# A change to a kernel

A Trainium2 kernel in raw Bass. Each change is traced through the code before it is run; then its result is given, and at the end why.

## The inputs

The reference program's inputs, by name, type and shape:

~~~text
x: float32 [32, 128, 128]
fside_Bx1x1024x16_0: float32 [32, 1, 128, 16]
cond_1024: float32 [32, 128]
L0_cond_W: float32 [128, 128]
L0_cond_fc_bias: float32 [128]
L0_attn_c: float32 [16, 64, 8]
L0_attn_Wq: float32 [128, 128]
L0_attn_bq: float32 [128]
L0_attn_Wk: float32 [128, 128]
L0_attn_bk: float32 [128]
L0_attn_Wv: float32 [128, 128]
L0_attn_bv: float32 [128]
L0_attn_Wo: float32 [128, 128]
L0_attn_bo: float32 [128]
L0_attn_rel_table: float32 [127, 16]
L0_cond2_W: float32 [128, 256]
L0_cond2_b: float32 [128]
L0_cond2_alpha: float32 [128]
L0_ffn_Wg: float32 [8, 128]
L0_ffn_ln_scale: float32 [8, 128]
L0_ffn_ln_bias: float32 [8, 128]
L0_ffn_W1: float32 [8, 128, 32]
L0_ffn_b1: float32 [8, 32]
L0_ffn_W2: float32 [8, 32, 128]
L0_ffn_b2: float32 [8, 128]
L1_cond_Wx: float32 [128, 512]
L1_cond_Wh: float32 [128, 512]
L1_cond_b: float32 [512]
L1_attn_omega: float32 [64, 64]
L1_attn_wq: float32 [1024, 128]
L1_attn_wk: float32 [1024, 128]
L1_attn_wv: float32 [1024, 128]
L1_attn_wo: float32 [128, 1024]
L1_attn_bo: float32 [128]
L1_cond2_Wx: float32 [128, 512]
L1_cond2_Wh: float32 [128, 512]
L1_cond2_b: float32 [512]
L1_ffn_Wr: float32 [128, 16]
L1_ffn_br: float32 [16]
L1_ffn_W1: float32 [16, 128, 128]
L1_ffn_b1: float32 [16, 128]
L1_ffn_g1: float32 [16, 128]
L1_ffn_be1: float32 [16, 128]
L1_ffn_W2: float32 [16, 128, 128]
L1_ffn_b2: float32 [16, 128]
L2_cond_Wx: float32 [128, 512]
L2_cond_Wh: float32 [128, 512]
L2_cond_b: float32 [512]
L2_attn_W_q: float32 [128, 128]
L2_attn_W_dkv: float32 [128, 32]
L2_attn_W_uk: float32 [32, 128]
L2_attn_W_uv: float32 [32, 128]
L2_attn_W_o: float32 [128, 128]
L2_attn_ln_gamma: float32 [32]
L2_attn_ln_beta: float32 [32]
L2_cond2_W_z: float32 [128, 128]
L2_cond2_U_z: float32 [128, 128]
L2_cond2_C_z: float32 [128, 128]
L2_cond2_b_z: float32 [128]
L2_cond2_W_r: float32 [128, 128]
L2_cond2_U_r: float32 [128, 128]
L2_cond2_C_r: float32 [128, 128]
L2_cond2_b_r: float32 [128]
L2_cond2_W: float32 [128, 128]
L2_cond2_U: float32 [128, 128]
L2_cond2_C: float32 [128, 128]
L2_cond2_b: float32 [128]
L2_ffn_ew: float32 [6, 3]
L2_ffn_act_w: float32 [6]
L2_ffn_We: float32 [20, 128, 128]
L2_ffn_be: float32 [20, 128]
L2_ffn_Wq: float32 [6, 128, 128]
L2_ffn_Wk: float32 [6, 128, 128]
L2_ffn_Wv: float32 [6, 128, 128]
L2_ffn_Wo: float32 [6, 128, 128]
L2_ffn_ln_g: float32 [128]
L2_ffn_ln_b: float32 [128]
L3_cond_weight: float32 [128, 128]
L3_attn_Wq: float32 [128, 128]
L3_attn_Wk: float32 [128, 128]
L3_attn_Wv: float32 [128, 128]
L3_attn_Wo: float32 [128, 128]
L3_cond2_router_W: float32 [256, 8]
L3_cond2_router_bias: float32 [8]
L3_cond2_w1: float32 [128, 256]
L3_cond2_w3: float32 [128, 256]
L3_cond2_w2: float32 [256, 128]
L3_cond2_W1e: float32 [8, 128, 128]
L3_cond2_W2e: float32 [8, 128, 128]
L3_ffn_Wp: float32 [128, 128]
L3_ffn_sim_matrix: float32 [8, 128]
L3_ffn_temperature: float32 []
L3_ffn_W1: float32 [8, 128, 512]
L3_ffn_b1: float32 [8, 512]
L3_ffn_W2: float32 [8, 512, 128]
L3_ffn_b2: float32 [8, 128]
~~~

## The kernel

This version passes the check below. Parts that the changes do not touch are left out, as marked.

~~~python
import math
from contextlib import ExitStack, contextmanager
import numpy as np
import concourse.bass as bass
from concourse import mybir
F32 = mybir.dt.float32
ALU = mybir.AluOpType
ACT = mybir.ActivationFunctionType
AX_X = mybir.AxisListType.X
P = 128
NB = 32
NTOK = NB * P
BANK = 512
CHUNK = 512
# ... lines 15 to 50 left out
class Core:
    def __init__(self, nc, ctx):
# ... lines 53 to 57 left out
        self.gates = ctx.enter_context(nc.sbuf_tensor("gates", [P, NB * 16], F32))
        self.ctile = ctx.enter_context(nc.sbuf_tensor("constants", [P, WIDTH["const"]], F32))
        self.ps = ctx.enter_context(nc.psum_tensor("banks", [P, 8, BANK], F32))
# ... lines 61 to 63 left out
        self.const = View(self.ctile, "const")
    def gate(self, ne):
# ... lines 66 to 69 left out
def stage_scope(nc):
    before = nc.snapshot_sems()
# ... lines 72 to 82 left out
def past(eng, sem, value):
    if not isinstance(value, int) or value > 0:
        eng.wait_ge(sem, value)
def tok(t, n):
    return bass.ds(t, n)
def low_rank_stage(core, dram, rel):
    nc, w, ps = core.nc, core.pack(0), core.ps
    with stage_scope(nc) as ctx:
        sb = lambda name, shape: ctx.enter_context(nc.sbuf_tensor("lr_" + name, shape, F32))
        sem = lambda name: nc.alloc_semaphore("lr_" + name)
# ... lines 93 to 95 left out
        left = sb("left", [P, 2, P])
        split = sem("split")
# ... lines 98 to 104 left out
            sp.dma_start(core.ctile[:, :], dram["const"]).then_inc(core.loaded["const"], 16)
# ... lines 106 to 108 left out
        def _(pool):
            pool.memset(core.fill[:, :], 0.0).then_inc(core.filled, 1)
            pool.wait_ge(core.loaded["f"], 16)
            def copy(b, p, first):
                if not first:
                    pool.wait_ge(gram_done, b - 1)
                pool.tensor_copy(factor[:, p, :], core.b[0:16, tok(b * P, P)]).then_inc(factor_ready, 1)
# ... lines 116 to 140 left out
        def _(dve):
# ... lines 142 to 150 left out
            def split_bias(h):
                done = h * 4
                whole = w("relT").rearrange("p (h q) -> p h q", q=P)[:, tok(h, 1), :]
                parts = [rel[:, k, :].rearrange("p (h q) -> p h q", q=P)[:, tok(h, 1), :] for k in range(3)]
                first, second = left[:, 0, :].unsqueeze(1), left[:, 1, :].unsqueeze(1)
                past(dve, split, done)
                dve.tensor_copy(parts[0], whole).then_inc(split, 1)
                dve.wait_ge(split, done + 1)
                dve.tensor_tensor(first, whole, parts[0], ALU.subtract).then_inc(split, 1)
                dve.wait_ge(split, done + 2)
                dve.tensor_copy(parts[1], first).then_inc(split, 1)
                dve.wait_ge(split, done + 3)
                dve.tensor_tensor(second, first, parts[1], ALU.subtract).then_inc(split, 1)
                dve.wait_ge(split, done + 4)
# ... lines 165 to 173 left out
        def _(act):
            act.wait_ge(shift_ready, 1)
            with act.Fori(0, NB // 2) as i:
                for p in range(2):
                    b = i * 2 + p
                    act.wait_ge(y_done, b + 1)
                    act.activation(core.a[:, tok(b * P, P)], ps[:, 2 + p, 0:P], ACT.Gelu,
                                   bias=shift[:, tok(b, 1)]).then_inc(gelu_done, 1)
def attention_stage(core, name, steps, unroll, heads, cfg, next_load=None):
    nc, ps, const = core.nc, core.ps, core.const
    dh = P // heads
    per = 32 // dh
    batches = 4 // per
# ... lines 187 to 194 stand in the diff
        km = sb("k_masked", [P, 2, per, nt])
# ... lines 196 to 210 stand in the diff
        bufs = cfg(nc, ctx, s, name, qt, km, ot)
        added = bufs.get("added")
        free = s["bank_read"] if added is not None else s["max_ready"]
# ... lines 214 to 239 left out
        @block.sync
        def _(sp):
            if next_load is not None:
# ... lines 243 to 249 stand in the diff
            pool.wait_ge(s["zero_ready"], 1)
            for p in range(4):
# ... lines 252 to 278 stand in the diff
                bias = bufs.get("bias")
                if bias is not None:
                    for g in range(4):
                        bias(pe, ps[:, g, :].rearrange("p (t j) -> p t j", t=4))
                for bb in range(batches):
                    for g in range(4):
                        rows = slice(32 * g, 32 * g + 32)
                        last = pe.matmul(ps[:, g, bb * per * P:(bb + 1) * per * P].rearrange("p (t j) -> p t j", t=per),
                                         qt[rows, p, bb * P:(bb + 1) * P], km[rows, p, :, bb * P:(bb + 1) * P],
# ... lines 288 to 297 stand in the diff
                bias = bufs.get("bias_turned")
                if bias is not None:
                    for g in range(4):
                        bias(pe, ps[:, KEYS + g, :].rearrange("p (t j) -> p t j", t=4), g)
                for t in range(4):
                    for g in range(4):
                        rows, bb, r = slice(32 * g, 32 * g + 32), t // per, t % per
# ... lines 305 to 315 stand in the diff
                    for g in range(4):
                        rows = slice(32 * g, 32 * g + 32)
                        last = pe.matmul(ps[:, KEYS + g, t * P:(t + 1) * P], pick[rows, t, :], tm[rows, :], start=False,
# ... lines 319 to 329 stand in the diff
                                     vt[:, st.m % 4, slot(g, t), :], pt[:, g, t * P:(t + 1) * P], start=(g == 0),
# ... lines 331 to 375 stand in the diff
        def _(act):
            bufs["start"](act)
            act.wait_ge(s["ones_ready"], 1)
            def exps(st, g):
                act.wait_ge(s["turned_done"], st.n * 4 + (g + 1))
                past(act, s["pv_done"], st.n)
                act.activation(pt[:, g, :], ps[:, KEYS + g, :], ACT.Exp).then_inc(s["exp_done"], 1)
            def turned_back(st):
                act.wait_ge(s["back_done"], st.n + 1)
                past(act, s["out_done"], st.n)
                act.activation(ot[:, :], ps[:, BACK, 0:nt], ACT.Identity, bias=bufs["bv"](st.m)).then_inc(
                    s["ot_ready"], 1)
            def context(st):
                act.wait_ge(s["pv_done"], st.n + 1)
                past(act, s["ct_done"], st.n)
                act.activation(cx[:, :], ps[:, CTX, 0:regions * P], ACT.Copy).then_inc(s["cx_ready"], 1)
            def value(st):
                act.wait_ge(s["v_done"], st.n + 1)
                past(act, s["pv_done"], st.n - 3)
                cuts = own_columns(st.m % 4, 0, dh)
                if batches == 1:
                    src = ps[:, V, 0:nt].rearrange("p (b a c) -> p a b c", a=2, c=4 * dh)
                    for a in range(2):
                        last = act.activation(cuts[a].rearrange("p (b t) d -> p b t d", b=2), src[:, a].rearrange(
                            "p b (t d) -> p b t d", d=dh), ACT.Copy)
                else:
                    last = act.activation(cuts[0], ps[:, V, 0:nt].rearrange("p (h d) -> p h d", d=dh), ACT.Copy)
                last.then_inc(s["v_ready"], 1)
# ... lines 404 to 429 stand in the diff
                bank = ps[:, g, :].rearrange("p (t j) -> p t j", t=4)
# ... lines 431 to 438 stand in the diff
                past(dve, s["context_ready"], n)
                turned = ps[:, CT, 0:regions * P]
                sums, scale = by_tile(turned, dh, dh + 1), rs[:, :].rearrange(
                    "p (h g c) -> p h g c", g=2 if batches == 1 else 1, c=1)
                dve.reciprocal(scale, sums).then_inc(s["scale_ready"], 1)
                dve.wait_ge(s["scale_ready"], n + 1)
                past(dve, s["back_done"], n)
                if batches == 1:
                    dve.tensor_tensor(o[:, :].rearrange("p (h g d) -> p h g d", g=2, d=dh), by_tile(turned, 0, dh),
                                      scale.broadcast_to([P, 8, 2, dh]), ALU.mult).then_inc(s["context_ready"], 1)
                else:
                    tiles = turned.rearrange("p (g b r c) -> p g b r c", g=4, b=2, r=2)[:, :, :, :, 0:dh]
                    over = rs[:, :].rearrange("p (g b r) -> p g b r", g=4, b=2).unsqueeze(4)
                    dve.tensor_tensor(o[:, :].rearrange("p (b g r d) -> p g b r d", b=2, g=4, r=2), tiles,
                                      over.broadcast_to([P, 4, 2, 2, dh]), ALU.mult).then_inc(s["context_ready"], 1)
            def body(a, m, c, t):
                if m is not None:
                    for g in range(4):
# ... lines 457 to 467 stand in the diff
    with_bias = rel is not None
    def cfg(nc, ctx, s, name, qt, km, ot):
        src = ctx.enter_context(nc.sbuf_tensor(f"{name}_src", [P, 2, P], F32))
        zero = None if with_bias else ctx.enter_context(nc.sbuf_tensor(f"{name}_zero", [P, 1], F32))
        if with_bias:
            summed = ctx.enter_context(nc.sbuf_tensor(f"{name}_biased", [P, 2, BANK], F32))
            ident16 = ctx.enter_context(nc.sbuf_tensor(f"{name}_ident16", [P, P], mybir.dt.bfloat16))
        def start(eng):
            wait_pack(eng, core, k)
            if eng is nc.vector:
                if with_bias:
                    eng.tensor_copy(ident16[:, :], const("ident")).then_inc(s["own"], 1)
# ... lines 480 to 482 left out
        def pool(pool, st):
            n, m = st.n, st.m
            past(pool, s["v_done"], n - 1)
            pool.tensor_copy(src[:, m % 2, :], core.a[:, tok(n * P, P)]).then_inc(s["source_ready"], 1)
# ... lines 487 to 498 left out
        def act_q(act, st, bank):
            n, m = st.n, st.m
            act.wait_ge(s["k_ready"], n + 1)
            act.activation(qt[:, m % 2, :], ps[:, bank, 0:P], ACT.Identity, bias=bq).then_inc(s["q_ready"], 1)
        def dve_k(dve, st, bank, head_mask):
            n, m = st.n, st.m
            dve.wait_ge(s["qk_done"], n + 1)
            dve.scalar_tensor_tensor(out=km[:, m % 2, :, :], in0=ps[:, bank, P:2 * P].unsqueeze(1).broadcast_to([P, 4, P]),
                                     scalar=bk, in1=head_mask.unsqueeze(2).broadcast_to([P, 4, P]),
                                     op0=ALU.add, op1=ALU.mult).then_inc(s["k_ready"], 1)
# ... lines 509 to 530 left out
AHEAD = 4
UNROLL_T = 8
def layer0_attention(core, dram):
    with ExitStack() as ctx:
        rel = ctx.enter_context(core.nc.sbuf_tensor("rel_parts", [P, 3, 16 * P], mybir.dt.bfloat16))
# ... lines 536 to 547 left out
def in_group(bank, k, gates=1):
# ... lines 549 to 551 left out
    for _ in range(n):
        pe.matmul(core.ps[:, FILL, :], core.fill[:, 0:P], core.fill[:, :], start=True, stop=True)
def lstm_stage(core, name, k, next_load=None):
    nc, w, ps, const = core.nc, core.pack(k), core.ps, core.const
    PLACE = [(0, 0), (0, 1), (2, 0), (0, 2)]
    WIDE = AHEAD * NB
    with stage_scope(nc) as ctx:
        sb = lambda n, shape: ctx.enter_context(nc.sbuf_tensor(f"{name}_{n}", shape, F32))
        sem = lambda n: nc.alloc_semaphore(f"{name}_{n}")
# ... lines 561 to 567 left out
        z_done, o_done, sig_ready, cand_ready, o_ready, c_ready, tc_ready, h_ready, parts, c_set = map(
# ... lines 569 to 606 left out
        def _(act):
            def step(t, k):
                bank = k // AHEAD % 2
                act.wait_ge(z_done, t + 1)
                gates = in_group(ps[:, bank, :], k, 3)
                act.activation(sig[:, :, :], gates[:, 0:2, :], ACT.Sigmoid).then_inc(sig_ready, 1)
                act.activation(cand[:, :].unsqueeze(1), gates[:, 2:3, :], ACT.Tanh).then_inc(cand_ready, 1)
# ... lines 614 to 619 left out
        def _(dve):
            dve.memset(c[:, :], 0.0).then_inc(c_set, 1)
            dve.wait_ge(c_set, 1)
            def step(t, k):
                dve.wait_ge(sig_ready, t + 1)
                past(dve, c_ready, t)
                dve.tensor_tensor(fc[:, :], c[:, :], sig[:, 1, :], ALU.mult).then_inc(parts, 1)
                dve.wait_ge(cand_ready, t + 1)
                dve.tensor_tensor(ic[:, :], cand[:, :], sig[:, 0, :], ALU.mult).then_inc(parts, 1)
                dve.wait_ge(parts, t * 2 + 2)
# ... lines 630 to 652 left out
def lstm_experts_lstm_stage(core, dram):
    nc, ps, const = core.nc, core.ps, core.const
    packs = [core.pack(4), core.pack(3)]
    w = core.pack(3)
    NE, NQ = 16, 4
    HID, UNIT, TURNED, OUTPUT, SUM, TOTAL, LOGITS, GTURN, ROUTE = 18, 19, 20, 21, 22, 26, 5, 24, 18
    HBANK, TURN, OUT = 4, 6, 7
    RSRC, HSRC, GSRC = 4, 16, 20
    NEWTON, ROUTING = 12, 15
    FOLD, FOLD_BIAS = (0, 2, 4, 5), 7
    I32 = mybir.dt.int32
    B16 = mybir.dt.bfloat16
    gates = core.gate(NE)
    with stage_scope(nc) as ctx:
        sb = lambda n, shape, t=F32: ctx.enter_context(nc.sbuf_tensor(f"wave_{n}", shape, t))
        sem = lambda n: nc.alloc_semaphore("wave_" + n)
# ... lines 669 to 671 left out
        bias_w = sb("bias_parts", [96, 2, P], B16)
        bias_left = sb("bias_left", [4, 2, 2, P])
        bias_half = sb("bias_half", [4, 2, P], B16)
        pick = sb("gate_pick", [96, 4, AHEAD, NB], B16)
        w1 = sb("w1_centred", [P, NE * P])
# ... lines 677 to 687 stand in the diff
        sq = sb("square", [P, 2, 4, P + 1])
        var, half_var, inv, part = (sb(n, [P, 2, 4]) for n in ("variance", "half_variance", "inverse", "part"))
        shifted = sb("variance_shifted", [P, 2, 4], I32)
        newton_const = sb("newton_constants", [P, 2, 4])
        u = sb("units", [P, 2, BANK])
        ht = sb("hidden_turned", [P, 2, BANK])
# ... lines 694 to 700 stand in the diff
            "router_ready", "g_ready",
            "logits_done", "lg_ready", "route", "dist_ready", "dist_tanh", "gates_ready", "gt_done", "gt_ready",
            "h_done", "square_ready", "summed", "eps_ready", "const_ready", "shift_ready", "guess_ready", "newton",
# ... lines 704 to 721 left out
        def time_of(st, j, offset=0):
# ... lines 723 to 727 left out
        def _(pool):
# ... lines 729 to 737 left out
                pool.tensor_copy(src[:, m, :].rearrange("p (t b) -> p t b", t=AHEAD),
                                 positions(core.a, tile * 4, AHEAD)).then_inc(s["source_ready"], 1)
            def tile_gates(tile, m, group):
# ... lines 741 to 747 stand in the diff
                pool.wait_ge(s["guess_ready"], n + 1)
                past(pool, s["newton"], at)
                pool.tensor_tensor(hv, v, newton_const[:, 0, :], ALU.mult).then_inc(s["newton"], 1)
# ... lines 751 to 791 left out
        def _(pe):
# ... lines 793 to 825 left out
            def fold(st):
# ... lines 827 to 832 left out
                if st.c == 4:
                    pe.matmul(ps[:, FOLD_BIAS, 0:NE], const("center"), w("b1"), start=True, stop=True).then_inc(
                        s["fold_done"], 1)
                if st.c == 7:
                    pe.wait_ge(s["split"], 6)
# ... lines 838 to 844 left out
            def logits(st, tile):
                pe.wait_ge(s["router_ready"], tile + 1)
                past(pe, s["gelu_ready"], st.s(-TURNED))
                pe.matmul(ps[:, TURN, 0:NE], router_src[:, (st.c - LOGITS) // 4 % 2, :], w("Wr"), start=True, stop=True).then_inc(
                    s["logits_done"], 1)
# ... lines 850 to 863 stand in the diff
                if q == 0:
                    pe.wait_ge(s["source_ready"], tile + 1)
                past(pe, s["unit_ready"], n - 1)
                bank = HBANK + q % 2
                pe.matmul(ps[:, bank, :], ones[:, :], b1_rows[:, q * CHUNK:(q + 1) * CHUNK], start=True, stop=False,
# ... lines 869 to 871 left out
            def output(n, q, stored):
                pe.wait_ge(s["gelu_ready"], n + 1)
                past(pe, s["y_added"], n)
                if stored is not None:
                    pe.wait_ge(s["stored"], stored + 1)
                for j in range(4):
                    last = pe.matmul(ps[:, OUT, j * P:(j + 1) * P], ht[:, q % 2, j * P:(j + 1) * P],
                                     w("W2", (4 * q + j) * P, P), start=True, stop=True)
                last.then_inc(s["y_done"], 1)
            def turn(n, q, scored, turned):
# ... lines 882 to 885 left out
                if turned is not None:
                    pe.wait_ge(s["gt_ready"], turned + 1)
# ... lines 888 to 920 left out
        def _(act):
# ... lines 922 to 941 left out
                act.wait_ge(s["c_ready"], st.s(1))
                act.activation(tc[:, lo:hi, :], c2[:, lo:hi, :], ACT.Tanh, scale=0.5).then_inc(s["tc_ready"], 1)
            def gates_kept(st, tile):
# ... lines 945 to 951 stand in the diff
            def body(st, known):
                js = running(st, known)
# ... lines 954 to 970 left out
        def _(dve):
            def prepare(j, k):
# ... lines 973 to 976 left out
                dve.tensor_scalar(v("b", rows=3), v("b", rows=3), 0.5, None, ALU.mult).then_inc(s["halved"], 1)
                dve.wait_ge(s["halved"], done + 3)
                at = 0 if j == 1 else 5
                split = lambda ins: ins.then_inc(s["bias_split"], 1)
# ... lines 981 to 986 left out
                split(dve.tensor_tensor(bias_left[:, 1, j, :], bias_left[:, 0, j, :], bias_half[:, j, :],
                                        ALU.subtract))
                split(dve.tensor_copy(bias_w[32:36, j, :], bias_half[:, j, :]))
                dve.wait_ge(s["bias_split"], at + 5)
                dve.tensor_copy(bias_w[64:68, j, :], bias_left[:, 1, j, :]).then_inc(s["bias_ready"], 1)
            dve.memset(bias_w[:, :, :], 0.0).then_inc(s["c_set"], 1)
            dve.memset(pick[:, :, :, :], 0.0).then_inc(s["c_set"], 1)
# ... lines 994 to 1000 stand in the diff
                    "p (g b) -> p g b", g=4).unsqueeze(2).broadcast_to([4, 4, AHEAD, NB])).then_inc(s["bias_ready"], 1)
            prepare(1, 3)
            def fold(st):
                if st.c < NQ:
                    q = st.c
                    dve.wait_ge(s["fold_done"], q + 1)
                    dve.tensor_copy(w1[:, q * CHUNK:(q + 1) * CHUNK], ps[:, FOLD[q], :]).then_inc(s["folded"], 1)
                if st.c == 4:
                    dve.wait_ge(s["fold_done"], NQ + 1)
                    dve.tensor_copy(b1_left[:, 0, :], ps[:, FOLD_BIAS, 0:NE]).then_inc(s["folded"], 1)
                    dve.wait_ge(s["folded"], NQ + 1)
                    link = Chain(dve, s["split"])
                    left = [b1_left[:, 0, :], b1_left[:, 1, :], b1_left[:, 0, :]]
                    for part_ in range(3):
                        link(dve.tensor_copy(b1_half[:, part_, :], left[part_]))
                        if part_ < 2:
                            link(dve.tensor_tensor(left[part_ + 1], left[part_], b1_half[:, part_, :], ALU.subtract))
                    link(dve.tensor_copy(b1_parts[:, :, :], b1_half[:, :, :]))
# ... lines 1019 to 1025 stand in the diff
            def cell(st, lo, hi):
                dve.wait_ge(s["th_ready"], st.s(1))
                past(dve, s["c_ready"], st.s())
                dve.scalar_tensor_tensor(out=fc[:, lo:hi, :], in0=th[:, lo:hi, 1, :], scalar=1.0, in1=c2[:, lo:hi, :],
                                         op0=ALU.add, op1=ALU.mult).then_inc(s["parts"], 1)
                dve.scalar_tensor_tensor(out=ic[:, lo:hi, :], in0=th[:, lo:hi, 0, :], scalar=1.0,
                                         in1=th[:, lo:hi, 3, :], op0=ALU.add, op1=ALU.mult).then_inc(s["parts"], 1)
                dve.wait_ge(s["parts"], st.s(1) * 2)
# ... lines 1034 to 1064 left out
            def route_second(group):
                pick_best(work[:, :, :], m2, hot2, group, 6)
                past(dve, s["gates_ready"], group)
                dve.tensor_tensor(dist[:, :], m1[:, :], m2[:, :], ALU.subtract).then_inc(s["dist_ready"], 1)
            def route_gates(group):
# ... lines 1070 to 1074 left out
                dve.tensor_scalar(gates[:, tok(group * 4, 4), :], hot1[:, :, :], 0.5, None, ALU.mult).then_inc(
                    s["gates_ready"], 1)
            def sums(n, q):
                dve.wait_ge(s["square_ready"], n + 1)
                past(dve, s["inv_ready"], n - 1)
                dve.tensor_reduce(var[:, q % 2, :], sq[:, q % 2, :, :], AX_X, ALU.add).then_inc(s["summed"], 1)
# ... lines 1081 to 1088 left out
            def units(n, q):
                dve.wait_ge(s["inv_ready"], n + 1)
                past(dve, s["turn_done"], n - 1)
                dve.tensor_tensor(u[:, q % 2, :].rearrange("p (e j) -> p e j", e=4),
                                  ps[:, HBANK + q % 2, :].rearrange("p (e j) -> p e j", e=4),
                                  inv[:, q % 2, :].unsqueeze(2).broadcast_to([P, 4, P]), ALU.mult).then_inc(
                    s["unit_ready"], 1)
            def add(st, n, tile, q):
# ... lines 1097 to 1099 left out
                    dve.wait_ge(s["g_ready"], tile + 1)
                    past(dve, s["sum_ready"], tile - 1)
                past(dve, s["y_added"], n)
                for j in range(4):
                    e = 4 * q + j
                    y, gate = ps[:, OUT, j * P:(j + 1) * P], g[:, m, e:e + 1]
# ... lines 1106 to 1144 left out
def leaky_stage(core, next_load=None):
    nc, w, ps, const = core.nc, core.pack(1), core.ps, core.const
    with stage_scope(nc) as ctx:
        sb = lambda n, shape: ctx.enter_context(nc.sbuf_tensor(f"leaky_{n}", shape, F32))
        sem = lambda n: nc.alloc_semaphore(f"leaky_{n}")
        gate = sb("gate", [P, 1, NB])
# ... lines 1151 to 1203 left out
def gru_stage(core, next_load=None):
    nc, w, ps, const = core.nc, core.pack(5), core.ps, core.const
    with stage_scope(nc) as ctx:
        sb = lambda n, shape: ctx.enter_context(nc.sbuf_tensor(f"gru_{n}", shape, F32))
        sem = lambda n: nc.alloc_semaphore(f"gru_{n}")
        start_state = sb("start_state", [P, 1, NB])
        shift = sb("shift", [P, 3, NB])
        r, z, rh, cand, zh, rest, zc = (sb(n, [P, 1, NB]) for n in ("r", "z", "rh", "cand", "zh", "rest", "zc"))
# ... lines 1212 to 1305 left out
def norm_stage(core, name, k, src, dst, m, lhs, mean, eps, gamma=None, beta=None, add_to=None, prepare=None):
    nc, ps, const = core.nc, core.ps, core.const
    with stage_scope(nc) as ctx:
        sb = lambda n, shape: ctx.enter_context(nc.sbuf_tensor(f"{name}_{n}", shape, F32))
        sem = lambda n: nc.alloc_semaphore(f"{name}_{n}")
# ... lines 1311 to 1403 left out
def router_stage(core, name, k, src, ne, router, gate_fn, gates, extra=None, act_fn=None, pe_first=None, next_load=None):
    nc, ps = core.nc, core.ps
    with stage_scope(nc) as ctx:
        sb = lambda n, shape: ctx.enter_context(nc.sbuf_tensor(f"{name}_{n}", shape, F32))
        sem = lambda n: nc.alloc_semaphore(f"{name}_{n}")
        logits_done, own, act_done, dve_ready = map(sem, ["logits_done", "own", "act_done", "dve_ready"])
        bufs = extra(sb, sem) if extra is not None else {}
# ... lines 1411 to 1442 left out
def expert_stage(core, name, k, ne, gates, hidden, out_rhs, depth, rows_of, b2=None, shared=None, finish=None,
                 next_load=None, setup=None, n_hidden=None):
    nc, ps, const = core.nc, core.ps, core.const
    nj = n_hidden
    slots = 2 * max(depth, 1) if depth > 1 else 3
    with stage_scope(nc) as ctx:
        sb = lambda n, shape: ctx.enter_context(nc.sbuf_tensor(f"{name}_{n}", shape, F32))
        sem = lambda n: nc.alloc_semaphore(f"{name}_{n}")
        hs = sb("hidden", [P, slots, CHUNK])
        acc = sb("acc", [P, 4, P])
        g = sb("gate", [P, 4, ne])
        gt = sb("gate_turned", [ne, 4, P])
        s = {n: sem(n) for n in ["g_ready", "gt_done", "gt_ready", "init_done", "h_done", "h_ready", "y_done",
                                 "y_added", "sum_turned", "stored", "used"]}
        bufs = setup(sb, sem, s) if setup is not None else {}
# ... lines 1458 to 1471 left out
                pool.tensor_copy(g[:, :, :], gates[:, bass.ds(c * 4, 4), :]).then_inc(s["g_ready"], 1)
# ... lines 1473 to 1572 left out
def layer0_expert_stage(core):
    nc, w, ps, const = core.nc, core.pack(1), core.ps, core.const
    NE, TILES, PER = 8, 2, 4
    GATE, OUT = 2, 4
    gates = core.gate(NE)
    with stage_scope(nc) as ctx:
        sb = lambda n, shape: ctx.enter_context(nc.sbuf_tensor(f"experts0_{n}", shape, F32))
        sem = lambda n: nc.alloc_semaphore("experts0_" + n)
# ... lines 1581 to 1715 left out
    w, ps = core.pack(7), core.ps
# ... lines 1717 to 1757 left out
    w, ps, const = core.pack(7), core.ps, core.const
# ... lines 1759 to 1828 left out
    w, ps = core.pack(7), core.ps
# ... lines 1830 to 1834 left out
def linear_attention_stage(core, next_load=None):
    nc, w, ps, const = core.nc, core.pack(2), core.ps, core.const
    NJ, DH = 8, 64
    NP = NJ // 2
    QK, VAL, PHI, SCORE, SUMS, OUT = 0, 1, 2, 4, 6, 7
# ... lines 1840 to 1842 left out
    with stage_scope(nc) as ctx:
        sb = lambda n, shape: ctx.enter_context(nc.sbuf_tensor(f"lin_{n}", shape, F32))
        sem = lambda n: nc.alloc_semaphore(f"lin_{n}")
# ... lines 1846 to 1849 left out
        vt = sb("value", [P, 4, HEADS, DH + 1])
# ... lines 1851 to 1853 left out
        o = sb("context", [P, 2, 2, P])
# ... lines 1855 to 1870 left out
        def quarters():
            for a in range(2):
                for hh in range(2):
                    rows = slice(DH * hh, DH * (hh + 1))
# ... lines 1875 to 1889 left out
        def _(pe):
            wait_pack(pe, core, 2)
            def project(st):
                if st.m == 0:
                    pe.wait_ge(s["source_ready"], st.u + 1)
                x = src[:, slot(st), :]
                past(pe, s["sq_ready"], st.n)
                for a in range(2):
                    for t, name in enumerate(("wqT", "wkT")):
                        last = pe.matmul(ps[:, QK, (2 * a + t) * P:(2 * a + t + 1) * P],
                                         w(name, (2 * st.m + a) * P, P), x, start=True, stop=True)
                last.then_inc(s["qk_done"], 1)
            def value(st):
                past(pe, s["v_ready"], st.n)
                pe.matmul(ps[:, VAL, 0:2 * P], src[:, slot(st), :], w("wvT", 2 * st.m * P, 2 * P), start=True,
                          stop=True).then_inc(s["v_done"], 1)
# ... lines 1906 to 1919 left out
            def scores(st):
# ... lines 1921 to 1923 left out
                for a in range(2):
                    for half in range(2):
                        rows = slice(DH * half, DH * (half + 1))
# ... lines 1927 to 1946 left out
            def output(st):
                pe.wait_ge(s["ct_ready"], st.n + 1)
                for j in range(NJ):
                    last = pe.matmul(ps[:, OUT, 2 * P:3 * P], w("woT", j * P, P), ot[:, j, :], start=(j == 0),
                                     stop=(j == NJ - 1))
                last.then_inc(s["out_done"], 1)
# ... lines 1953 to 1996 left out
        def _(dve):
# ... lines 1998 to 2004 left out
            def value(st):
                dve.wait_ge(s["v_done"], st.n + 1)
                past(dve, s["sum_done"], st.n - 3)
                dve.tensor_copy(vt[:, st.m % 4, :, 0:DH], ps[:, VAL, 0:2 * P].rearrange(
                    "p (h d) -> p h d", h=HEADS)).then_inc(s["v_ready"], 1)
# ... lines 2010 to 2015 left out
            def normalise(st):
                n = st.n
                dve.wait_ge(s["sum_done"], n + 1)
                total = ps[:, SUMS, 0:HEADS * (DH + 1)].rearrange("p (h d) -> p h d", h=HEADS)
                past(dve, s["inv_ready"], n)
                dve.tensor_scalar(den[:, :], total[:, :, DH], 1.0e-6, None, ALU.add).then_inc(s["den_ready"], 1)
                dve.wait_ge(s["den_ready"], n + 1)
                past(dve, s["context_ready"], n)
                dve.reciprocal(inv[:, :], den[:, :]).then_inc(s["inv_ready"], 1)
                dve.wait_ge(s["inv_ready"], n + 1)
                past(dve, s["ct_done"], n - 1)
                dve.tensor_tensor(o[:, st.m % 2, :, :].rearrange("p a (h d) -> p (a h) d", h=2), total[:, :, 0:DH],
                                  inv[:, :].unsqueeze(2).broadcast_to([P, HEADS, DH]), ALU.mult).then_inc(
                    s["context_ready"], 1)
            def output(st):
                dve.wait_ge(s["out_done"], st.u + 1)
                xb = core.x[:, tok(st.u * P, P)]
                dve.scalar_tensor_tensor(out=xb, in0=ps[:, OUT, 2 * P:3 * P], scalar=w("bo"), in1=xb, op0=ALU.add,
                                         op1=ALU.add).then_inc(s["out_read"], 1)
# ... lines 2035 to 2047 left out
    nc, w, ps, const = core.nc, core.pack(4), core.ps, core.const
# ... lines 2049 to 2059 left out
def latent_attention(core):
    w, const, ps = core.pack(4), core.const, core.ps
    def cfg(nc, ctx, s, name, qt, km, ot):
        sb = lambda n, shape: ctx.enter_context(nc.sbuf_tensor(f"{name}_{n}", shape, F32))
# ... lines 2064 to 2066 left out
        ident16, mask16 = [ctx.enter_context(nc.sbuf_tensor(f"{name}_{n}", [P, P], mybir.dt.bfloat16))
# ... lines 2068 to 2073 left out
                eng.tensor_copy(ident16[:, :], const("ident")).then_inc(s["own"], 1)
# ... lines 2075 to 2109 left out
            dve.tensor_tensor(qt[:, p, :], even[:, 0, :], odd[:, 0, :], ALU.add).then_inc(s["q_ready"], 1)
# ... lines 2111 to 2120 left out
def cell_weights_stage(core, comp, comp_bias, edge, edge_bias, turn):
    nc, w, ps = core.nc, core.pack(5), core.ps
    with stage_scope(nc) as ctx:
        sem = lambda n: nc.alloc_semaphore(f"cellw_{n}")
# ... lines 2125 to 2151 left out
def cell_attention(core, comp, comp_bias, edge, edge_bias, turn):
    w, const, ps = core.pack(5), core.const, core.ps
    def cfg(nc, ctx, s, name, qt, km, ot):
# ... lines 2155 to 2191 left out
        def act_q(act, st, bank):
# ... lines 2193 to 2210 left out
def layer2_cells(core, next_load=None):
    nc = core.nc
    with ExitStack() as ctx:
        sb = lambda n, shape: ctx.enter_context(nc.sbuf_tensor("cellw_" + n, shape, F32))
# ... lines 2215 to 2221 left out
def modulated_stage(core):
    nc, w, ps, const = core.nc, core.pack(6), core.ps, core.const
    with stage_scope(nc) as ctx:
        sb = lambda n, shape: ctx.enter_context(nc.sbuf_tensor(f"mod_{n}", shape, F32))
        sem = lambda n: nc.alloc_semaphore(f"mod_{n}")
# ... lines 2227 to 2301 left out
def program(nc, dram, out):
    with ExitStack() as ctx:
        core = Core(nc, ctx)
# ... lines 2305 to 2321 left out
        for _, run in stages:
            run()
        with ExitStack() as end:
            stored = end.enter_context(nc.semaphore("stored"))
# ... lines 2326 to 2330 left out
def host_layout(i):
    f = np.float32
    part = np.arange(P)
    c = {}
    c["ident"] = np.eye(P, dtype=f)
    c["center"] = np.eye(P, dtype=f) - f(1.0 / P)
# ... lines 2337 to 2343 stand in the diff
    inv = (1.0 / 10000.0 ** (np.arange(4, dtype=f) / 4)).astype(f)
    angle = (part[None, :].astype(f) * inv[(part % 8) % 4][:, None]).astype(f)
    c["cos"] = np.cos(angle).astype(f)
    c["sin"] = (np.sin(angle) * np.where(part % 8 < 4, -1.0, 1.0)[:, None]).astype(f)
    c["center32"] = np.eye(32, dtype=f) - f(1.0 / 32)
    c["mean32"] = np.full((32, P), 1.0 / 32, f)
# ... lines 2350 to 2411 left out
    for name, parts in dict(const=c, p0=p0, p1=p1, p2=p2, p3=p3, p4=p4, p5=p5, p6=p6, p7=p7).items():
# ... lines 2413 to 2430 left out
~~~

## The check

Each version is built for the chip and then run in the instruction-level simulator with its race detector on. The run must end, and the outputs must be finite and agree with the reference within bounds. A version can fail by a data race, a semaphore race, a deadlock, NaN or inf, wrong values, a read of memory that it has not written, or a refusal by the build. The simulator fills memory that was never written with NaN and refuses most reads of bytes that still belong to an earlier tile.

## Change 1, to the kernel above

~~~diff
--- before.py
+++ after.py
@@ -187,8 +187,8 @@
     nt = batches * P
     regions = 4 if batches == 2 else 2
     head_mask = const("head8" if dh == 8 else "head16")
-    QK, V, OUT, CT, KEYS, CTX, BACK = 0, 1, 2, 3, 4, 4, 5
-    TOP = BANK - P
+    CTX, TOP, OUT, CT, KEYS, QK, BACK, V = 0, 1, 2, 3, 4, 4, 5, 6
+    B16 = mybir.dt.bfloat16
     with stage_scope(nc) as ctx:
         sb = lambda n, shape: ctx.enter_context(nc.sbuf_tensor(f"{name}_{n}", shape, F32))
         sem = lambda n: nc.alloc_semaphore(f"{name}_{n}")
@@ -196,15 +196,17 @@
         qt = sb("query", [P, 2, nt])
         vt = sb("value", [P, 4, 16, 32])
         pt = sb("probs", [P, 4, BANK])
-        mt = sb("row_max", [P, P])
-        tm = sb("max_turned", [P, P])
-        pick = sb("max_pick", [P, 4, P])
+        mt = sb("row_max", [P, 16])
+        left = sb("max_left", [P, 16])
+        parts, tm, ident16 = [ctx.enter_context(nc.sbuf_tensor(f"{name}_{n}", [P, P], B16))
+                              for n in ("max_parts", "max_turned", "ident_half")]
+        pick = ctx.enter_context(nc.sbuf_tensor(f"{name}_max_pick", [P, 4, P], B16))
         cx = sb("context", [P, regions * P])
         rs = sb("row_scale", [P, 16])
         o = sb("normalised", [P, nt])
         ot = sb("normalised_turned", [P, nt])
         s = {n: sem(n) for n in ["zero_ready", "ones_ready", "top_set", "qk_done", "q_ready", "k_ready", "v_done",
-                                 "v_ready", "scores_done", "max_ready", "bank_read", "m_done", "m_ready",
+                                 "v_ready", "scores_done", "max_ready", "bank_read", "split", "parts_ready", "m_done", "m_ready",
                                  "turned_done", "exp_done", "pv_done", "cx_ready", "ct_done", "scale_ready",
                                  "context_ready", "back_done", "ot_ready", "out_done", "out_read", "source_ready",
                                  "own"]}
@@ -243,7 +245,8 @@
                 next_load(sp)
         @block.gpsimd
         def _(pool):
-            pool.memset(mt[:, :], 0.0).then_inc(s["top_set"], 1)
+            pool.memset(parts[:, :], 0.0).then_inc(s["top_set"], 1)
+            pool.tensor_copy(ident16[:, :], const("ident")).then_inc(s["top_set"], 1)
             pool.tensor_copy(pick[:, :, :], const("top_pick").unsqueeze(2).broadcast_to([P, 4, P])).then_inc(
                 s["top_set"], 1)
             pool.memset(vt[:, :, :, :], 0.0).then_inc(s["zero_ready"], 1)
@@ -252,27 +255,42 @@
                 for cut in own_columns(p, dh, dh + 1):
                     last = pool.memset(cut, 1.0)
             last.then_inc(s["ones_ready"], 1)
+            def split_max(st):
+                n = st.n
+                tops, rest = [tile[:, :].rearrange("p (g t) -> p g t", g=4) for tile in (mt, left)]
+                part = [parts[:, :].rearrange("p (g c) -> p g c", g=4)[:, :, 4 * k:4 * k + 4] for k in range(3)]
+                pool.wait_ge(s["max_ready"], n * 4 + 4)
+                past(pool, s["m_done"], n)
+                pool.tensor_copy(part[0], tops).then_inc(s["split"], 1)
+                pool.wait_ge(s["split"], n * 3 + 1)
+                pool.tensor_tensor(rest, tops, part[0], ALU.subtract).then_inc(s["split"], 1)
+                pool.wait_ge(s["split"], n * 3 + 2)
+                pool.tensor_copy(part[1], rest).then_inc(s["split"], 1)
+                pool.wait_ge(s["split"], n * 3 + 3)
+                pool.tensor_tensor(part[2], rest, part[1], ALU.subtract).then_inc(s["parts_ready"], 1)
             def body(a, m, c, t):
                 if a is not None:
                     bufs["pool"](pool, a)
+                if m is not None:
+                    split_max(m)
             run(pool, body)
         @block.tensor
         def _(pe):
             bufs["start"](pe)
-            pe.wait_ge(s["top_set"], 2)
-            def project(st, newest):
-                if newest is not None:
-                    pe.wait_ge(free, newest.n * 4 + 1)
+            pe.wait_ge(s["top_set"], 3)
+            def project(st, before):
+                if before is not None:
+                    pe.wait_ge(s["exp_done"], before.n * 4 + 1)
                 bufs["pe_qk"](pe, st, QK).then_inc(s["qk_done"], 1)
-            def value(st, newest):
-                if newest is not None:
-                    pe.wait_ge(free, newest.n * 4 + 2)
+            def value(st, before):
+                if before is not None:
+                    pe.wait_ge(s["exp_done"], before.n * 4 + 3)
                 bufs["pe_v"](pe, st, V).then_inc(s["v_done"], 1)
             def scores(st):
                 n, p = st.n, st.m % 2
                 pe.wait_ge(s["k_ready"], n + 1)
                 pe.wait_ge(s["q_ready"], n + 1)
-                pe.wait_ge(s["v_ready"], n + 1)
+                past(pe, s["cx_ready"], n - 1)
                 past(pe, s["m_ready"], n)
                 past(pe, s["out_read"], n - 2)
                 past(pe, s["context_ready"], n - 1)
@@ -288,10 +306,12 @@
                                          start=bias is None, stop=True, skip_group_check=bias is not None)
                         if bb == batches - 1:
                             last.then_inc(s["scores_done"], 1)
-            def turned_scores(st, before, oldest):
+            def turned_scores(st, newest, oldest):
                 n, p = st.n, st.m % 2
-                if before is not None:
-                    pe.wait_ge(s["cx_ready"], before.n + 1)
+                if newest is not None:
+                    pe.wait_ge(s["k_ready"], newest.n + 1)
+                    pe.wait_ge(s["q_ready"], newest.n + 1)
+                    pe.wait_ge(s["v_ready"], newest.n + 1)
                 if oldest is not None:
                     pe.wait_ge(s["ot_ready"], oldest.n + 1)
                 past(pe, s["exp_done"], n * 4)
@@ -305,11 +325,10 @@
                         pe.matmul(ps[:, KEYS + g, t * P:(t + 1) * P], km[rows, p, r, bb * P:(bb + 1) * P],
                                   qt[rows, p, bb * P:(bb + 1) * P], start=(bias is None and t == 0), stop=False,
                                   skip_group_check=True)
-            def turn_max(st, newest):
-                pe.wait_ge(s["max_ready"], st.n * 4 + 4)
-                if newest is not None:
-                    pe.wait_ge(s["v_ready"], newest.n + 1)
-                pe.transpose(ps[:, V, TOP:TOP + P], mt[:, :], const("ident")).then_inc(s["m_done"], 1)
+            def turn_max(st):
+                pe.wait_ge(s["parts_ready"], st.n + 1)
+                past(pe, s["m_ready"], st.n)
+                pe.matmul(ps[:, TOP, 0:P], parts[:, :], ident16[:, :], start=True, stop=True).then_inc(s["m_done"], 1)
             def shift(st):
                 pe.wait_ge(s["m_ready"], st.n + 1)
                 for t in range(4):
@@ -319,11 +338,14 @@
                                          stop=True, skip_group_check=True)
                         if t == 3:
                             last.then_inc(s["turned_done"], 1)
-            def context(st, g):
+            def context(st, g, newest):
                 n = st.n
                 pe.wait_ge(s["exp_done"], n * 4 + (g + 1))
                 if g == 0:
                     past(pe, s["cx_ready"], n)
+                    pe.wait_ge(s["v_ready"], n + 1)
+                    if newest is not None:
+                        pe.wait_ge(free, newest.n * 4 + 1)
                 region, _ = place(g)
                 for t in range(4):
                     last = pe.matmul(ps[32 * t:32 * t + 32, CTX, region * P:(region + 1) * P],
@@ -331,45 +353,48 @@
                                      stop=(g == 3), skip_group_check=True)
                 if g == 3:
                     last.then_inc(s["pv_done"], 1)
-            def turn_context(st):
+            def turn_context(st, newest):
                 n = st.n
+                if newest is not None:
+                    pe.wait_ge(free, newest.n * 4 + 4)
                 pe.wait_ge(s["cx_ready"], n + 1)
                 past(pe, s["context_ready"], n)
                 for r in range(regions):
                     last = pe.transpose(ps[:, CT, r * P:(r + 1) * P], cx[:, r * P:(r + 1) * P], const("ident"))
                 last.then_inc(s["ct_done"], 1)
-            def turn_back(st):
+            def turn_back(st, before):
                 pe.wait_ge(s["context_ready"], st.n + 1)
+                past(pe, s["ot_ready"], st.n)
+                if before is not None:
+                    pe.wait_ge(s["exp_done"], before.n * 4 + 2)
                 for bb in range(batches):
                     last = pe.transpose(ps[:, BACK, bb * P:(bb + 1) * P], o[:, bb * P:(bb + 1) * P], const("ident"))
                 last.then_inc(s["back_done"], 1)
-            def output(st):
+            def output(st, newest):
+                if newest is not None:
+                    pe.wait_ge(free, newest.n * 4 + 3)
                 pe.wait_ge(s["ot_ready"], st.n + 1)
                 past(pe, s["out_read"], st.n)
                 bufs["pe_out"](pe, st, OUT).then_inc(s["out_done"], 1)
             def body(a, m, c, t):
                 if m is not None:
                     scores(m)
+                if a is not None:
+                    project(a, c)
+                if t is not None:
+                    turn_back(t, c)
+                if a is not None:
+                    value(a, c)
                 if c is not None:
-                    context(c, 0)
-                    context(c, 1)
+                    for g in range(4):
+                        context(c, g, m)
                 if t is not None:
-                    turn_back(t)
-                if a is not None:
-                    project(a, m)
+                    output(t, m)
                 if c is not None:
-                    context(c, 2)
-                    context(c, 3)
-                if a is not None:
-                    value(a, m)
+                    turn_context(c, m)
                 if m is not None:
-                    turned_scores(m, c, t)
-                    turn_max(m, a)
-                if c is not None:
-                    turn_context(c)
-                if t is not None:
-                    output(t)
-                if m is not None:
+                    turn_max(m)
+                    turned_scores(m, a, t)
                     shift(m)
             run(pe, body)
         @block.scalar
@@ -404,26 +429,25 @@
             def max_turned(st):
                 act.wait_ge(s["m_done"], st.n + 1)
                 past(act, s["turned_done"], st.n * 4)
-                act.activation(tm[:, :], ps[:, V, TOP:TOP + P], ACT.Copy).then_inc(s["m_ready"], 1)
+                act.activation(tm[:, :], ps[:, TOP, 0:P], ACT.Copy).then_inc(s["m_ready"], 1)
             def body(a, m, c, t):
                 if c is not None:
                     for g in range(4):
                         exps(c, g)
                 if t is not None:
                     turned_back(t)
+                if a is not None:
+                    value(a)
                 if c is not None:
                     context(c)
-                if a is not None:
-                    value(a)
+                if a is not None and "act_q" in bufs:
+                    bufs["act_q"](act, a, QK)
                 if m is not None:
                     max_turned(m)
-                if a is not None and "act_q" in bufs:
-                    bufs["act_q"](act, a, QK)
             run(act, body)
         @block.vector
         def _(dve):
             bufs["start"](dve)
-            dve.wait_ge(s["top_set"], 2)
             def maxima(st, g):
                 n = st.n
                 dve.wait_ge(s["scores_done"], n * 4 + (g + 1))
@@ -431,8 +455,8 @@
                 if added is not None:
                     bank = added(dve, bank, n, g, s["bank_read"])
                 if g == 0:
-                    past(dve, s["m_done"], n)
-                dve.tensor_reduce(mt[:, 32 * g:32 * g + 4], bank, AX_X, ALU.max).then_inc(s["max_ready"], 1)
+                    past(dve, s["parts_ready"], n)
+                dve.tensor_reduce(mt[:, 4 * g:4 * g + 4], bank, AX_X, ALU.max).then_inc(s["max_ready"], 1)
             def normalise(st):
                 n = st.n
                 dve.wait_ge(s["ct_done"], n + 1)
@@ -457,11 +481,11 @@
                         maxima(m, g)
                 if a is not None:
                     bufs["dve_k"](dve, a, QK, head_mask)
-                if c is not None:
-                    normalise(c)
                 if t is not None:
                     dve.wait_ge(s["out_done"], t.n + 1)
                     bufs["dve_out"](dve, t, OUT).then_inc(s["out_read"], 1)
+                if c is not None:
+                    normalise(c)
             run(dve, body)
 def plain_attention(core, k, rel=None):
     w, const, ps = core.pack(k), core.const, core.ps
@@ -677,11 +701,11 @@
         b1_parts = sb("b1_parts", [P, 3, NE])
         b1_left = sb("b1_left", [P, 2, NE])
         b1_half = sb("b1_half", [P, 3, NE], B16)
-        b1_rows = sb("b1_rows", [3, NE * P], B16)
-        ones = sb("ones", [3, P], B16)
+        b1_rows = sb("b1_rows", [P, NE * P], B16)
+        ones = sb("ones", [P, P], B16)
         router_src = sb("router_src", [P, 2, P])
         src = sb("src", [P, 2, P])
-        g = sb("gate", [P, 2, NE])
+        g = sb("gate", [P, 2, P])
         lg = sb("logits", [P, NB, NE])
         m1, m2, best, dist = (sb(n, [P, 4]) for n in ("first", "second", "best", "distance"))
         hot1, hot2, work = (sb(n, [P, 4, NE]) for n in ("hot1", "hot2", "work"))
@@ -694,7 +718,7 @@
         acc = sb("acc", [P, 2, 4, P])
         two = sb("sum_of_two", [P, 2, P])
         total_in = sb("sum_of_four", [P, 2, P])
-        gt = sb("gates_turned", [NE, 2, P])
+        gt = sb("gates_turned", [P, 2, P])
         s = {n: sem(n) for n in [
             "halved", "bias_split", "bias_ready", "z_done", "th_ready", "parts", "c_ready", "gate_ready", "tc_ready",
             "h_ready", "c_set", "fold_done", "folded", "split", "rows_done", "rows_ready", "source_ready",
@@ -741,7 +765,7 @@
                 pool.wait_ge(s["gates_ready"], group + 1)
                 past(pool, s["y_added"], tile * 4 - 4)
                 past(pool, s["gt_done"], tile - 1)
-                pool.tensor_copy(g[:, m, :].unsqueeze(1), gates[:, tok(tile, 1), :]).then_inc(s["g_ready"], 1)
+                pool.tensor_copy(g[:, m, 0:NE].unsqueeze(1), gates[:, tok(tile, 1), :]).then_inc(s["g_ready"], 1)
             def newton(n, q):
                 m, at = q % 2, n * NEWTON
                 v, hv, y, z = var[:, m, :], half_var[:, m, :], inv[:, m, :], part[:, m, :]
@@ -850,14 +874,14 @@
             def gates_turn(st, tile):
                 pe.wait_ge(s["g_ready"], tile + 1)
                 past(pe, s["gelu_ready"], st.s(-TURNED))
-                pe.transpose(ps[0:NE, TURN, 0:P], g[:, (st.c - GTURN) // 4 % 2, :], const("ident")).then_inc(
+                pe.transpose(ps[:, TURN, 0:P], g[:, (st.c - GTURN) // 4 % 2, :], const("ident")).then_inc(
                     s["gt_done"], 1)
             def total(st, tile):
                 m = (st.c - TOTAL) // 4 % 2
                 pe.wait_ge(s["sum_ready"], tile + 1)
                 pe.wait_ge(s["gt_ready"], tile + 1)
                 past(pe, s["y_added"], st.s(-OUTPUT) if (st.c - OUTPUT) < 4 * NB else 4 * NB)
-                pe.matmul(ps[:, OUT, 0:P], w("b2", rows=NE), gt[:, m, :], start=True, stop=False)
+                pe.matmul(ps[:, OUT, 0:P], w("b2"), gt[:, m, :], start=True, stop=False)
                 pe.matmul(ps[:, OUT, 0:P], total_in[:, m, :], const("ident"), start=False, stop=True).then_inc(
                     s["total_done"], 1)
             def hidden(st, n, tile, q):
@@ -945,7 +969,7 @@
                 m = (st.c - GTURN) // 4 % 2
                 act.wait_ge(s["gt_done"], tile + 1)
                 past(act, s["total_done"], tile - 1)
-                act.activation(gt[:, m, :], ps[0:NE, TURN, 0:P], ACT.Copy).then_inc(s["gt_ready"], 1)
+                act.activation(gt[0:NE, m, :], ps[0:NE, TURN, 0:P], ACT.Copy).then_inc(s["gt_ready"], 1)
             def distance(group):
                 act.wait_ge(s["dist_ready"], group + 1)
                 act.activation(dist[:, :], dist[:, :], ACT.Tanh, scale=0.5).then_inc(s["dist_tanh"], 1)
@@ -994,7 +1018,9 @@
             dve.memset(c2[:, :, :], 0.0).then_inc(s["c_set"], 1)
             dve.memset(sq[:, :, :, P:P + 1], 1.0e-5).then_inc(s["eps_ready"], 1)
             dve.memset(ones[:, :], 1.0).then_inc(s["rows_ready"], 1)
-            dve.wait_ge(s["c_set"], 3)
+            for tile in (b1_rows[:, :], g[:, :, :], gt[:, :, :]):
+                dve.memset(tile, 0.0).then_inc(s["c_set"], 1)
+            dve.wait_ge(s["c_set"], 6)
             dve.wait_ge(s["eps_ready"], 1)
             for base in (0, 32, 64):
                 dve.tensor_copy(pick[base:base + 4, :, :, :], const("gate_pick", rows=4).rearrange(
@@ -1019,7 +1045,7 @@
                 if st.c == 8:
                     dve.wait_ge(s["rows_done"], 1)
                     for q in range(NQ):
-                        last = dve.tensor_copy(b1_rows[:, q * CHUNK:(q + 1) * CHUNK], ps[0:3, FOLD[q], :])
+                        last = dve.tensor_copy(b1_rows[0:3, q * CHUNK:(q + 1) * CHUNK], ps[0:3, FOLD[q], :])
                     last.then_inc(s["rows_ready"], 1)
                 if st.c == 12:
                     prepare(0, 4)
@@ -2337,7 +2363,7 @@
     c["mean"] = np.full((P, P), 1.0 / P, f)
     c["head8"] = ((part[:, None] % 32) // 8 == np.arange(4)[None, :]).astype(f) * f(8 ** -0.5)
     c["head16"] = ((part[:, None] % 32) // 16 == np.arange(2)[None, :]).astype(f) * f(16 ** -0.5)
-    c["top_pick"] = -(part[:, None] % 32 == np.arange(4)[None, :]).astype(f)
+    c["top_pick"] = -(part[:, None] % 32 % 4 == np.arange(4)[None, :]).astype(f) * (part[:, None] % 32 < 12)
     c["causal_add"] = np.where(part[:, None] >= part[None, :], f(0), f(MASKED))
     c["causal_mul"] = (part[:, None] <= part[None, :]).astype(f)
     c["gate_pick"] = np.repeat(np.eye(4, dtype=f), NB, axis=1)
~~~

### Trace

1. Hunks in order.
- Banks: CTX 0, TOP 1, OUT 2, CT 3, KEYS 4–7, QK 4, BACK 5, V 6.
- Tiles: `mt`, `left` [P,16] fp32; `parts`, `tm`, `ident16`, `pick` bf16; semaphores `split`, `parts_ready`.
- Pool start: zeroes `parts`, copies `ident16`; `top_set` reaches 3.
- Pool `split_max`; PE `project` and `value` wait on `exp_done`; `scores` trades `v_ready` for `cx_ready`.
- `turned_scores` waits on `k_ready`, `q_ready`, `v_ready` of `newest`.
- `turn_max` becomes a bf16 matmul into bank 1.
- `context`, `turn_context`, `turn_back`, `output` get new waits; PE body reordered.
- ACT: `max_turned` reads bank 1; body reordered; DVE drops its `top_set` wait.
- `maxima` writes `mt[:, 4g:4g+4]` after `parts_ready`; DVE output precedes `normalise`.
- Wave stage: `b1_rows`, `ones`, `g`, `gt` widen; full transpose into TURN; `w("b2")` unsliced; three memsets, `c_set` 6; writes limited to `0:NE` and `0:3`.
- Host: `top_pick` covers 12 rows per quadrant.

2. Pipeline. `run` is left out. `past(pe, s["exp_done"], n * 4)` for m = n and `context_ready` n−1 in `scores` fit trip i with a = i, m = i−1, c = i−2, t = i−3. Trip 0 has only a = 0. Trip 1 has a = 1, m = 0, with c and t None.

3. Values of the split. `part[k]` for group g covers columns 32g+4k to 32g+4k+3. The matmul `parts.T @ ident16` puts column 32g+4k+t on row 32g+4k+t of `tm`. `top_pick` is −1 where row%32 < 12 and row%4 == t, so `shift` subtracts the three parts. Columns 12–31 of each group hold the memset zeros. `maxima` fills all 16 columns of `mt`, so the dropped memset and the dropped DVE wait are not needed. The arithmetic agrees.

4. Pool ordering and legality. The first `part[0]` write follows `max_ready` 4, which follows `scores_done`, which follows PE's `top_set` 3: ordered after the memset. For n = 5 the waits are `max_ready` 24, `m_done` 5, `split` 16, 17, 18, with three increments per trip. Can `rest` be overwritten while the previous trip's last subtract still reads it? `max_ready` 4n+4 follows `past(dve, s["parts_ready"], n)`, which closes that and also the write of `mt`. All Pool operands are in SBUF and lie on the same partitions. On mixed fp32 and bf16 operands for Pool, the Trainium skill ("GPSIMD Engine Reference") states only that the ordinary elementwise path computes in fp32. The names `_ident_half` and `_ident16` differ.

5. Banks 0–3, trip 6 (m = 5, c = 4, t = 3). `scores(5)` overwrites them after the last readers:
- bank 0: ACT `context(3)`, `cx_ready` 4 = n−1;
- bank 1: `max_turned(4)`, `m_ready` 5;
- bank 2: `dve_out(2)`, `out_read` 3;
- bank 3: `normalise(3)`, `context_ready` 4.

Later in the trip, `context` g = 0 waits `free` 21, `output` waits 23, `turn_context` waits 24. `turn_max` waits `parts_ready` 6, which implies `max_ready` 24. In the tail, where m is None, the previous trip's `parts_ready` wait already covers the maxima, and `cx_ready`, `out_read`, `context_ready` cover the rest. These banks are guarded on every trip.

6. Banks 4–7, trip 6. `project` waits `exp_done` 17 (bank 4), `turn_back` 18 (bank 5), `value` 19 (bank 6). `turned_scores(5, a=6, t=3)` waits `k_ready`, `q_ready`, `v_ready` 7, `ot_ready` 4 and `exp_done` 20 before it refills all four banks. In the last trip `turn_back` with c None still has `past(pe, s["ot_ready"], st.n)`. The steady state and the tail hold.

7. Banks 4 and 6, trips 0 and 1. Trip 0: PE writes bank 4 and bank 6. ACT `value(0)` reads `ps[:, V, 0:nt]` and raises `v_ready` to 1. `turned_scores` does not run, since m is None. Trip 1: `scores(0)` waits `k_ready` 1 and `q_ready` 1, which frees bank 4 for `project(1)`. Next `value(1, None)` skips its wait and `pe_v` writes bank 6.

What orders that write after ACT's read of bank 6? In the old code it was `pe.wait_ge(s["v_ready"], n + 1)` in `scores(0)`, and the diff removes that line. The new `v_ready` waits sit in `context` (first run in trip 2) and in `turned_scores(0, a=1)`, after `value(1)`.

The only remaining path is `q_ready` 1. In `plain_attention` it comes from `act_q(0)`, issued behind `value(0)` on ACT. The Trainium skill ("PSUM — Partial Sum Buffer") calls that queue strict FIFO, and this path rests on that order. In `latent_attention` `q_ready` is raised by `dve.tensor_tensor(qt[:, p, :], ...)`. The test `"act_q" in bufs` exists while plain and cell both define `act_q`, which points to latent having none. There no increment from ACT lies between the read and the write. The bodies of `pe_v` are left out. On the printed lines, PE's write and ACT's read of bank 6 are unordered: a data race and a bank collision.

8. Deadlock, trip 6. PE `turn_back(3)` needs `context_ready` 4 from the previous trip. ACT runs exps, `turned_back` (`back_done` 4), `value(6)` (`v_done` 7, `pv_done` 3), `context(4)`, `act_q` (`k_ready` 7), `max_turned` (`m_done` 6), with `k_ready` from DVE and the others in the order PE supplies them. DVE takes maxima, `dve_k`, `out_done` 4, `ct_done` 5, matching PE's `output` before `turn_context`. Pool copies source 6 before `split_max(5)`, so `project(6)` is not held behind it. No cycle appears.

9. Wave stage. `c_set` is raised by `bias_w`, `pick`, `c2` and three new memsets, 6 in all, matching the wait.
- `g`: Pool writes after `gates_ready`, raised by DVE after that wait. The transpose reads columns 16–127 as zeros.
- `gt`: rows 16–127 stay zero, since ACT writes only `0:NE` after `gt_done`.
- `b1_rows`: rows 3–127 are zero, so the 128-row `ones` adds only the three parts.
- TURN: the wider transpose stays in bank 6 behind `gelu_ready`, and `turn` waits `gt_ready`.
- `w("b2")`: rows 16–127 are multiplied by zero; the packing of those rows is left out.

Growth is 896 bytes per partition for `g`, too small to need a sum.

10. Weighing. Values, counts, the steady-state bank guards and the wave stage close on printed lines. The prologue of the attention pipeline does not: `value(1, None)` writes bank 6 with no wait on `v_ready` 1. The missing order is structural in `latent_attention`, and rests on ACT queue order alone in the other configurations. A refusal of the Pool bf16 subtracts, or unfilled `b2` rows, has no support in the printed lines. A `v_ready` wait inside an unseen `pe_v` would close the race, but the old `scores` wait made one unnecessary. The forecast is a data race on bank 6 in trip 1.

Verdict before the run: it fails with a data race (chance of passing: 24 in 100).

### Result

The version failed with a data race.

~~~text
PsumBankConflict: PSUM bank conflict (core 0): PE WRITE(banks) and the earlier Activation READ(banks) both use PSUM bank 6, partitions 0-31, and nothing orders them: the earlier instruction is Activation instruction #2563 and engine PE is only synchronized with Activation instructions through #2561.
Prior Instruction I-15257 : ACT Activation out=[dt.float32@attn2_value_set+265:[[2048, 128], [32, 8], [1, 8]]] in=[dt.float32@banks_set+3104:[[4096, 128], [64, 2], [1, 32]], 0, 1, 0] func=ActivationFunctionType.Copy  update:S[attn2_v_ready]++1
Current Instruction I-14386 :  PE Matmult out=[dt.float32@banks_set+3072:[[4096, 128], [1, 128]]] in=[dt.float32@weights0_set+1792:[[5377, 32], [1, 128]], dt.float32@attn2_latent_set+128:[[256, 32], [1, 128]]] start_tensor_calc=True stop_tensor_calc=True tile_size=(32, 128) tile_position=(0, 0)  update:S[attn2_v_done]++1
~~~

## Trying a fix

Step 7 found this fault. Activation #2563 is the second half of `value(0)`, raising `attn2_v_ready`; the PE matmul to bank 6 is `value(1, None)`, and PE knows Activation only through #2561. PE needs `v_ready` n before `value(n)`; waiting there leaves `scores` free as intended.

~~~diff
--- before.py
+++ after.py
@@ -284,4 +284,5 @@
                 bufs["pe_qk"](pe, st, QK).then_inc(s["qk_done"], 1)
             def value(st, before):
+                past(pe, s["v_ready"], st.n)
                 if before is not None:
                     pe.wait_ge(s["exp_done"], before.n * 4 + 3)
~~~

Every write of bank 6 by `value(n)` now follows ACT's read for n−1. No cycle arises: that read needs `v_done` n, raised a trip earlier, and a `pv_done` three trips older. The next `v_ready` increment needs `v_done` n+1, so it follows the new wait. No space is added. The remaining risk is a second fault hidden behind this one, in left-out latent code or the wave stage. Chance of passing: 80 in 100.

The patched version passed the check.

The run confirms the fault and the one added wait; the patched version was not run on a chip. It cures the fault: `value(1)` now waits for `v_ready` 1. From trip 2 on, the wait repeats what `turned_scores` already waited for in the trip before. It gives up only PE's freedom in trip 1 to write bank 6 before ACT `value(0)` ends. `project(1)` needs no such mend, since `scores(0)` waits for `k_ready` 1 and `q_ready` 1. Not all readers of bank 4 in `latent_attention` are printed; the passing run reports no race there.

## Why change 1 failed

The rule is that a PE write and an ACT read of one PSUM bank and quadrant need an order, whichever bytes they touch. Before the change, `pe.wait_ge(s["v_ready"], n + 1)` in `scores` gave it. The Trainium skill ("PSUM — Partial Sum Buffer") states that two engines there at once raise `PSUM_COLLISION` and reads mostly return wrong data. A chip is harmed when the two overlap or the matmul lands first (not run).

The trace in hindsight. Step 7 decided it. Step 2 inferred the pipeline from waits because `run` is left out; the message agrees with that reading. Step 7 guessed that `latent_attention` has no `act_q` and that the unseen `pe_v` holds no `v_ready` wait. The operand `attn2_latent_set` makes that stage likely. The message puts PE behind Activation only through #2561, so no wait of PE before the write, printed or left out, covered the read by #2563.

The build accepted the Pool bf16 operands weighed in steps 4 and 10. The patched version passed, so under the check neither these nor the `b2` rows of step 9 hid a second fault. The results do not settle whether `act_q` orders the other configurations on a chip without the added wait (not run).

To carry over. When a software pipeline moves a PSUM bank or a wait, check the first trips, where guards under `if before is not None` are skipped: each write of a bank needs an order after its previous reader there too, for example from a wait on that reader's semaphore.
